# A change to a kernel

A Trainium2 kernel in raw Bass. Each change is traced through the code before it is run; then its result is given, and at the end why.

## The inputs

The reference program's inputs, by name, type and shape:

~~~text
x: float32 [4096, 64]
adj: float32 [4096, 4096]
L0_gnn_W: float32 [64, 64]
L0_gnn_b: float32 [64]
L1_gnn_W: float32 [64, 64]
L1_gnn_b: float32 [64]
L1_gnn_scale: float32 []
L1_gnn_Wq: float32 [64, 64]
L1_gnn_bq: float32 [64]
L1_gnn_scale_q: float32 []
L1_gnn_Wk: float32 [64, 64]
L1_gnn_bk: float32 [64]
L1_gnn_scale_k: float32 []
L1_gnn_att_bias: float32 []
L1_gnn_att_scale: float32 []
L2_gnn_weight: float32 [64, 64]
L2_gnn_bias: float32 [64]
L3_gnn_weight: float32 [64, 64]
L3_gnn_bias: float32 [64]
~~~

## The kernel

This version passes the check below. Parts that the changes do not touch are left out, as marked.

~~~python
import concourse.bass as bass
from concourse import mybir
from contextlib import ExitStack
F32 = mybir.dt.float32
BF16 = mybir.dt.bfloat16
F16 = mybir.dt.float16
U8 = mybir.dt.uint8
I16 = mybir.dt.int16
ALU = mybir.AluOpType
ACT = mybir.ActivationFunctionType
AX = mybir.AxisListType
N = 4096
D = 64
P = 128
T = N // P
BANK = 512
EPS = 1e-5
UNIT = 2 * BANK
# ... lines 19 to 22 left out
TG = T // G
# ... lines 24 to 31 left out
ROWS = D + 3
STRIP = BANK
ST = STRIP // P
NS = N // STRIP
# ... lines 36 to 39 left out
def triangle0(S):
    own, rest = [2 * S, 2 * S + 1], list(range(2 * S + 2, T // 4))
    return rest + own if S else own + rest
def triangle1(S):
    return list(range(2 * S + 2, T // 2)) + [2 * S, 2 * S + 1]
UNITS = ([(S, p) for S in range(NS // 2) for p in triangle0(S)]
         + [(S, p) for S in range(NS // 2) for p in range(T // 4, T // 2)]
         + [(S, p) for S in range(NS // 2, NS) for p in triangle1(S)])
NU = len(UNITS)
N0 = sum(p < T // 4 for S, p in UNITS)
FLIPS = (16, 18)
# ... lines 51 to 70 left out
def mirrored(n):
    S, p = UNITS[n]
    return p >= 2 * S + 2
# ... lines 74 to 85 left out
def graph_layers(nc, x, adj_t, codes, w0_t, b0, w1_t, b1, wq_t, bq, wk_t, bk, scalars, w2, b2, w3, b3, out):
    ctx = ExitStack()
    with ctx:
        def sb(name, shape, dt=F32):
            return ctx.enter_context(nc.sbuf_tensor(name, shape, dt))
        named = {}
        def sem(name):
            if name not in named:
                named[name] = ctx.enter_context(nc.semaphore(name))
            return named[name]
# ... lines 96 to 98 left out
        Y = sb("Y", [P, T, ROWS])
        TA = sb("TA", [P, N])
        TB = sb("TB", [P, N])
        work = sb("work", [P, 12 * SLOT])
        PS = ctx.enter_context(nc.psum_tensor("PS", [P, 8 * BANK], F32))
        def slot(k, n=1):
            return work[:, k * SLOT:(k + n) * SLOT]
        def nodes(ap):
            return ap.rearrange("p (t c) -> p t c", t=T)
        ident = sb("ident", [P, P])
        identh = sb("identh", [P, P], F16)
        wbd = {k: sb(f"wbd_{k}", [P, P]) for k in ("l0", "l1", "q", "k", "w2", "w3")}
        BIASES = ("l0", "l1", "q", "k", "w2", "w3")
        bias = sb("bias", [P, 6, D])
        brem = sb("brem", [P, 6, D])
        bcut = [sb(f"bcut{k}", [P, 6, D], BF16) for k in range(3)]
        brow = sb("brow", [P, 6, D], BF16)
        bones = sb("bones", [P, P], BF16)
        scal = sb("scal", [P, 5])
        esc = sb("esc", [P, 3])
        att_sc = sb("att_sc", [P, 3])
        half_top = sb("half_top", [P, 3])
        top, inv_top = sb("top", [P, 3]), sb("inv_top", [P, 3])
        deg = sb("deg", [P, T])
        ones = sb("ones", [P, 1])
        st = [sb(f"st{k}", [P, T]) for k in range(10)]
        kmask = sb("kmask", [P, 1])
        lscale = sb("lscale", [P, 1])
        tri_above = sb("tri_above", [P, P], BF16)
        tri_rest = sb("tri_rest", [P, P], BF16)
        tm = {k: sb(f"time_{k}", [P, T]) for k in ("h", "q", "k")}
        agg_v, agg_y = sb("agg_v", [P, T]), sb("agg_y", [P, T])
        cen = nodes(slot(10))
        sqr = nodes(slot(11))
        def grp(ap, g):
            return ap[:, g * TG:(g + 1) * TG]
        def over_c(v, g):
            return grp(v, g).unsqueeze(2).broadcast_to([P, TG, D])
        def banks(a, b):
            return PS[:, a * BANK:b * BANK]
        def z_of(first, g):
            return banks(first + 2 * g, first + 2 * g + 2).rearrange("p (t c) -> p t c", t=TG)
        q_hh, q_ll, k_hl = (slot(k).bitcast(F16) for k in range(3))
        HL = nodes(slot(5))
        HBq, HBk = nodes(slot(6)), nodes(slot(7))
        Q2 = slot(8).bitcast(F16).rearrange("p (t s c) -> p t s c", t=T, s=2)
        K2 = slot(9).bitcast(F16).rearrange("p (t s c) -> p t s c", t=T, s=2)
        att = slot(6).rearrange("p (k n) -> p k n", k=2)
        prob = slot(7, 2).rearrange("p (k n) -> p k n", k=4)
        def units_of(first, n):
            return work[:, first * UNIT:(first + n) * UNIT].rearrange("p (k n) -> p k n", k=n)
        root, lnr = units_of(0, ROT), units_of(2, ROT)
# ... lines 151 to 160 stand in the diff
            return ring[:, k, 0:UNIT] if k < RING else Hflat[:, 0:UNIT]
        def far(n):
            k = n % RING2
            return ring[:, k, UNIT:2 * UNIT] if k < RING else Hflat[:, UNIT:2 * UNIT]
        def z_banks(n):
            return banks(4 + 2 * (n % ROT), 6 + 2 * (n % ROT))
        Gn = work[:, 8 * UNIT:8 * UNIT + T * (D + 1)].rearrange("p (t c) -> p t c", t=T)
        mask = slot(4, 2).bitcast(BF16).rearrange("p (k n) -> p k n", k=4)
        made = slot(6, 2).bitcast(U8).rearrange("p (k n) -> p k n", k=MADE)
        code = ring[:, 2:4, :].rearrange("p r n -> p (r n)").bitcast(U8).rearrange("p (k n) -> p k n", k=CODES)
        def pw(q):
            k = (5, 6, 11, 18, 0, 1, 2, 3)[q % CAUGHT]
            return work[:, k * UNIT:(k + 1) * UNIT].bitcast(BF16)
        def part(ap, q):
            a, b = GROUPS[q]
            return ap[:, a:b]
        def over_part(v, q):
            a, b = GROUPS[q]
            return part(v, q).unsqueeze(2).broadcast_to([P, b - a, D])
        def S3(a, b, k):
            at = a // TG * HALF
            v = TB[:, at:at + 3 * HALF // 4].bitcast(BF16).rearrange("p (t s c) -> p t s c", t=TG, s=3)
            return v[:, a % TG:a % TG + b - a, k, :]
        def linear_out(q):
            a, b = GROUPS[q]
            bank = (1, 1, 2)[q]
            return PS[:, bank * BANK:bank * BANK + (b - a) * D].rearrange("p (t c) -> p t c", c=D)
        adj_tiles = adj_t.rearrange("(t p) n -> t p n", p=P)
        code_tiles = codes.rearrange("(t p) n -> t p n", p=P)
        x_nodes = x.rearrange("(t p) c -> p t c", p=P)
        out_nodes = out.rearrange("(t p) c -> p t c", p=P)
        def agg2_col(t):
            t -= max(a for a, b in GROUPS if a <= t)
            return (t // 7) * BANK + (t % 7) * (D + 1)
        def ring0(k):
            return ring[:, k, :] if k < RING else slot(k - RING)
        BEFORE = {"h": 0, "q": G, "k": 2 * G}
        LOADS0 = 16 * (2 * T // RING0)
        LOADS1 = LOADS0 + 16 * (2 * T // RING)
        def LOADS2(k):
            return LOADS1 if k < RING else LOADS0
        block = ctx.enter_context(nc.Block())
        @block.sync
        def _(sp):
            for g in (1, 0):
# ... lines 206 to 243 left out
            for n in range(NU):
                S, p = UNITS[n]
# ... lines 246 to 254 left out
                sp.dma_start(near(n).rearrange("p (q n) -> p q n", q=2),
                             adj_t[p * PAIR:(p + 1) * PAIR, S * STRIP:(S + 1) * STRIP].rearrange("(q p) n -> p q n", p=P))\
                  .then_inc(sem(f"near_loaded{k}"), 16)
                if mirrored(n):
                    sp.dma_start(far(n).rearrange("p (q n) -> p q n", q=ST),
                                 adj_t[S * STRIP:(S + 1) * STRIP, p * PAIR:(p + 1) * PAIR].rearrange("(q p) n -> p q n", p=P))\
# ... lines 261 to 266 left out
            def store_quarter(a):
                t = TG + a * TG // 2
                sp.wait_ge(sem("quarter_ready"), a + 1)
                sp.dma_start(out_nodes[:, t:t + TG // 2], X[:, t:t + TG // 2]).then_inc(sem("stored"), 16)
# ... lines 271 to 286 left out
        def _(pool):
# ... lines 288 to 301 left out
            nc.gpsimd.memset(lscale[0:D, :], -4.0).then_inc(sem("consts_ready"), 1)
            link(nc.gpsimd.memset(kmask[:, :], 0.0))
            link(nc.gpsimd.affine_select(out=kmask[:, :], in_=kmask[:, :], compare_op=ALU.not_equal, fill=KAPPA,
                                         base=-(D + 1), pattern=[[0, 1]], channel_multiplier=1))
            nc.gpsimd.affine_select(out=kmask[:, :], in_=kmask[:, :], compare_op=ALU.not_equal, fill=-KAPPA,
                                    base=-(D + 2), pattern=[[0, 1]], channel_multiplier=1)\
              .then_inc(sem("consts_ready"), 1)
            link(nc.gpsimd.memset(tri_above[:, :], -1.0))
            link(nc.gpsimd.affine_select(out=tri_above[:, :], in_=tri_above[:, :], compare_op=ALU.is_ge, fill=0.0,
                                         base=0, pattern=[[-1, P]], channel_multiplier=1))
            nc.gpsimd.affine_select(out=tri_above[:, :], in_=tri_above[:, :], compare_op=ALU.not_equal, fill=float(MAX_NEIGH),
                                    base=0, pattern=[[-1, P]], channel_multiplier=1).then_inc(sem("consts_ready"), 1)
            link(nc.gpsimd.memset(tri_rest[:, :], -1.0))
            link(nc.gpsimd.affine_select(out=tri_rest[:, :], in_=tri_rest[:, :], compare_op=ALU.is_ge, fill=0.0,
                                         base=0, pattern=[[1, P]], channel_multiplier=-1))
            nc.gpsimd.affine_select(out=tri_rest[:, :], in_=tri_rest[:, :], compare_op=ALU.not_equal,
                                    fill=-1.0 - MAX_NEIGH, base=0, pattern=[[-1, P]], channel_multiplier=1)\
              .then_inc(sem("consts_ready"), 1)
            nc.gpsimd.memset(TB[:, :], 0.0).then_inc(sem("consts_ready"), 1)
            def bias_piece(n):
                if n == 0:
                    pool.wait_ge(sem("biases_loaded"), 16 * 7)
                    link(nc.gpsimd.memset(brow[:, :, :], 0.0))
                if n == 1:
                    link(nc.gpsimd.tensor_copy(bcut[0][:, :, :], bias[:, :, :]))
                if n == 2:
                    link(nc.gpsimd.tensor_tensor(brem[:, :, :], bias[:, :, :], bcut[0][:, :, :], ALU.subtract))
                if n == 3:
                    link(nc.gpsimd.tensor_copy(bcut[1][:, :, :], brem[:, :, :]))
                if n == 4:
                    link(nc.gpsimd.tensor_tensor(bcut[2][:, :, :], brem[:, :, :], bcut[1][:, :, :], ALU.subtract))
                if 5 <= n < 8:
                    k = n - 5
                    nc.gpsimd.tensor_copy(brow[32 * k:32 * k + 1, :, :], bcut[k][32 * k:32 * k + 1, :, :]).then_inc(sem("brow_ready"), 1)
                    pool.wait_ge(sem("brow_ready"), k + 1)
            for n in range(8):
                pool.wait_ge(sem("agg0_done"), 2 * n + 1)
                bias_piece(n)
            for g in range(G):
                pool.wait_ge(sem("q_high"), g + 1)
                nc.gpsimd.tensor_tensor(grp(Q2, g)[:, :, 1, :], grp(HBq, g), grp(Q2, g)[:, :, 0, :], ALU.subtract)\
                  .then_inc(sem("q_low"), 1)
            def add_x1(name, count):
                pool.wait_ge(sem(name), count)
                nc.gpsimd.tensor_tensor(grp(X, 1), grp(X, 1), grp(cen, 1), ALU.add).then_inc(sem("x1_added"), 1)
# ... lines 347 to 355 stand in the diff
                nc.gpsimd.tensor_tensor(part(cen, q), part(Gn, q)[:, :, 0:D], over_part(agg_v, q), ALU.mult)\
                  .then_inc(sem("ball_part"), 1)
            for n in range(NU):
                pool.wait_ge(sem("pair_ready"), n + 1)
                pool.wait_ge(sem(f"near_loaded{n % RING2}"), 16 * (n // RING2 + 1))
                nc.gpsimd.tensor_tensor(near(n), sums(n), near(n), ALU.mult).then_inc(sem("near_ready"), 1)
                if n == 4:
                    add_x1("support_used", 2)
                if n - 1 in FLIPS:
                    sign_rows(FLIPS.index(n - 1))
                if n in (39, 55):
                    tangent_part(0 if n == 39 else 1)
            tangent_part(2)
            for g in range(G):
                pool.wait_ge(sem("ln_centred"), 3 * G + 2 + g)
                pool.wait_ge(sem("biases_loaded"), 16 * 7)
                nc.gpsimd.tensor_tensor(grp(X, g), grp(X, g), bias[:, 5:6, :].broadcast_to([P, TG, D]), ALU.add)\
                  .then_inc(sem("bias3_added"), 1)
        @block.tensor
        def _(pe):
            mm = nc.tensor.matmul
            def add(out_ap, lhsT, rhs, starts=False):
                return mm(out_ap, lhsT, rhs, start=starts, stop=True, skip_group_check=True)
            def to_nodes(rhs, at, dst, b=None):
                for a in range(2):
                    ins = to_nodes_bank(rhs, at, dst, a, b)
                return ins
            def to_nodes_bank(rhs, at, dst, a, b=None):
                if b is not None:
                    bias_rows(b, dst + a)
                for q in range(4):
                    o = banks(dst + a, dst + a + 1).rearrange("p (r b c) -> p b r c", r=2, b=4)
                    ins = mm(o[:, q, :, :], TA[:, at + a * BANK + q * P:at + a * BANK + (q + 1) * P], rhs,
                             start=b is None, stop=True, skip_group_check=True)
                return ins
            def bias_rows(b, bank):
                return mm(banks(bank, bank + 1).rearrange("p (t c) -> p t c", c=D), bones[0:96, :],
                          brow[0:96, b:b + 1, :].broadcast_to([96, BANK // D, D]), start=True, stop=True)
            def flip(src, g, dst):
                for u in range(g * TG // 2, (g + 1) * TG // 2):
                    ins = nc.tensor.transpose(PS[:, dst * BANK + u * P:dst * BANK + (u + 1) * P],
                                              src[:, 2 * u:2 * u + 2, :], ident[:, :])
                return ins
            def linear(w, b, g, dst):
                for a in (2 * g, 2 * g + 1):
                    if b is not None:
                        bias_rows(b, dst + a)
                    for u in range(4 * a, 4 * a + 4):
                        ins = mm(PS[:, dst * BANK + u * P:dst * BANK + (u + 1) * P], TA[:, u * P:(u + 1) * P], w,
# ... lines 405 to 410 left out
            def tile0(h, s, k, loaded, first):
                if first and h == 0 or s == TG:
                    pe.wait_ge(sem("feats0_ready"), 1 + s // TG)
                pe.wait_ge(sem(f"adj_loaded{k}"), loaded)
                for c in range(4):
                    ins = add(PS[D * (c % 2):D * (c % 2) + D, (2 * h + c // 2) * BANK:(2 * h + c // 2 + 1) * BANK],
                              H[:, T - 1 - s % T, :], ring0(k)[:, c * BANK:(c + 1) * BANK], first)
# ... lines 418 to 425 left out
            def counts(k, u, lhsT, starts=False):
                for c in range(2):
                    ins = add(PS[:, (4 + 2 * u + c) * BANK:(5 + 2 * u + c) * BANK], lhsT,
                              mask[:, k, u * UNIT + c * BANK:u * UNIT + (c + 1) * BANK], starts)
# ... lines 430 to 444 left out
            to_nodes(wbd["l0"][:, :], UNIT, 2, 0).then_inc(sem("z0_ready"), 1)
            pe.wait_ge(sem("codes_made"), 4 * T)
            pe.wait_ge(sem("deg_added"), 2 * T)
            for t in range(T):
                ins = mm(PS[:, 7 * BANK + t:7 * BANK + t + 1], TB[:, t * P:(t + 1) * P], ones[:, :], start=True, stop=True)
# ... lines 450 to 465 left out
            def fold(src, half, g, dst):
                o = banks(dst, dst + 2).bitcast(F16)
                for t in range(TG):
                    for r in range(2):
                        ins = nc.tensor.transpose(o[r * D:(r + 1) * D, t * P:(t + 1) * P], src[:, g * TG + t, half, :],
# ... lines 471 to 474 left out
                fold(Q2, 0, g, 4 + 2 * g).then_inc(sem("qhh_ready"), 1)
            for g in range(G):
                pe.wait_ge(sem("q_low"), g + 1)
                pe.wait_ge(sem("qhh_out"), g + 1)
                fold(Q2, 1, g, 4 + 2 * g).then_inc(sem("qll_ready"), 1)
            for g in range(G):
                pe.wait_ge(sem("k_high"), g + 1)
                pe.wait_ge(sem("k_low"), g + 1)
                o = banks(2 * g, 2 * g + 2).bitcast(F16)
                for t in range(TG):
                    ins = nc.tensor.transpose(o[:, t * P:(t + 1) * P], K2[:, g * TG + t, :, :], identh[:, :])
                ins.then_inc(sem("khl_ready"), 1)
            pe.wait_ge(sem("khl_out_a"), 1)
            pe.wait_ge(sem("khl_out_v"), 1)
            pe.wait_ge(sem("qll_out"), G)
            def scores(s, u):
                h, jt = divmod(s, T)
                m = 2 * s + u
                if m >= 2:
                    pe.wait_ge(sem("att_ready"), m - 1)
                for c in range(2):
                    i0 = h * HALF + u * UNIT + c * BANK
                    o = PS[:, (4 + 2 * u + c) * BANK:(5 + 2 * u + c) * BANK]
                    mm(o, k_hl[:, jt * P:(jt + 1) * P], q_hh[:, i0:i0 + BANK], start=True, stop=False)
                    ins = mm(o, k_hl[:, jt * P:(jt + 1) * P], q_ll[:, i0:i0 + BANK], start=False, stop=True)
                ins.then_inc(sem("scores_ready"), 1)
            def gather1(s, u):
                h, jt = divmod(s, T)
                m = 2 * s + u
                pe.wait_ge(sem("prob_ready"), m + 1)
                for c in range(2):
                    ins = add(PS[D * c:D * c + D, (2 * h + u) * BANK:(2 * h + u + 1) * BANK], HL[:, jt, :],
                              prob[:, m % 4, c * BANK:(c + 1) * BANK], jt == 0)
                ins.then_inc(sem("agg1_done"), 1)
            def flip_rows(out, first, end):
                for t in range(first, end):
                    ins = nc.tensor.transpose(out[:, (t - first) * P:(t - first + 1) * P], Zn[:, t, :], ident[:, :])
                return ins
            def first_half1(o):
                if o == 3:
                    pe.wait_ge(sem("sums_out1"), 1)
                    to_nodes(ident[:, :], 0, 0).then_inc(sem("support_ready"), 1)
                if o == 18:
                    pe.wait_ge(sem("support_used"), 1)
                    pe.wait_ge(sem("zn_ready"), 1)
                    flip_rows(PS[0:ROWS, 0:UNIT], 0, TG // 2).then_inc(sem("z_flipped"), 1)
# ... lines 521 to 527 stand in the diff
                scores(s, 1)
                if s == 2 * T - 1:
                    break
                if s:
                    gather1(s - 1, 0)
                    gather1(s - 1, 1)
                if s >= T:
                    first_half1(s - T)
            def second_half2(r):
                pe.wait_ge(sem("zn_ready"), 2)
                pe.wait_ge(sem("far_ready"), mirrors(FLIPS[0] - 1))
                if r:
                    pe.wait_ge(sem("zr_out"), 3)
                flip_rows(PS[0:ROWS, 0:UNIT], TG + r * TG // 2, TG + (r + 1) * TG // 2).then_inc(sem("z_flipped"), 1)
            def scores2(n):
                S, p = UNITS[n]
# ... lines 544 to 550 stand in the diff
                    r = (n - N0) // (TG // 4)
                    pe.wait_ge(sem("zr_out"), 3 + r)
                    pe.wait_ge(sem("zl_out"), 3 + r)
                if n >= ROT:
                    pe.wait_ge(sem("sum_ready"), n - ROT + 1)
                for q in range(2):
                    ins = mm(z_banks(n)[:, q * BANK:(q + 1) * BANK], TA[0:D + 1, (2 * p + q) * P:(2 * p + q + 1) * P],
                             TB[0:D + 1, S * STRIP:(S + 1) * STRIP], start=True, stop=True)
                ins.then_inc(sem("z_ready"), 1)
            def sides2(n):
# ... lines 561 to 572 stand in the diff
                if mirrors(n) == 1:
                    pe.wait_ge(sem("support_out1"), 1)
                else:
                    pe.wait_ge(sem("far_ready"), mirrors(n) - 1)
                if n == N0:
                    pe.wait_ge(sem("zr_out"), 4)
                if visited(n) and not (mirrored(n - 1) and visited(n - 1) == visited(n)):
                    pe.wait_ge(sem(visited(n)[0]), visited(n)[1])
                for i in range(ST):
                    for q in range(2):
                        c = i * PAIR + q * P
                        ins = nc.tensor.transpose(PS[:, c:c + P], sums(n)[:, q * BANK + i * P:q * BANK + (i + 1) * P], ident[:, :])
                ins.then_inc(sem("mirror_ready"), 1)
            def turn(q, src, bank):
                a, b = GROUPS[q]
                for u in range((b - a) // 2):
                    ins = nc.tensor.transpose(PS[:, bank * BANK + u * P:bank * BANK + (u + 1) * P],
                                              src[:, a + 2 * u:a + 2 * u + 2, :], ident[:, :])
                ins.then_inc(sem("turned"), 1)
            def through(q, w, b_row):
                a, b = GROUPS[q]
                bank = (1, 1, 2)[q]
                for u in range((b - a) // 2):
                    if u % 4 == 0 and b_row is not None:
                        bias_rows(b_row, bank + u // 4)
                    ins = mm(PS[:, bank * BANK + u * P:bank * BANK + (u + 1) * P], TA[:, a * D + u * P:a * D + (u + 1) * P], w,
                             start=b_row is None, stop=True, skip_group_check=True)
                ins.then_inc(sem("through"), 1)
            def to_tangent(q):
                pe.wait_ge(sem("tan_ready"), q + 1)
                turn(q, cen, 0)
            def weighted(q):
                pe.wait_ge(sem("turned_out"), 2 * q + 1)
                through(q, wbd["w2"][:, :], 4)
            def to_last(q):
                pe.wait_ge(sem("feats_ready_l3"), q + 1)
                turn(q, cen, 0)
            def weighted_last(q):
                pe.wait_ge(sem("turned_out"), 2 * q + 2)
                through(q, wbd["w3"][:, :], None)
            def last_passage2(n):
                if n not in VISITS:
                    return
                pe.wait_ge(sem("far_ready"), mirrors(n - 1))
                if visited(n - 1):
# ... lines 618 to 634 left out
            def gather2_near(n):
                S, p = UNITS[n]
                pe.wait_ge(sem("near_ready"), n + 1)
                if opens(n) and n:
                    pe.wait_ge(sem("near_out"), segments(n))
                for q in range(2):
                    ins = add(PS[0:D + 1, 2 * BANK:3 * BANK], Zn[:, 2 * p + q, 0:D + 1], near(n)[:, q * BANK:(q + 1) * BANK],
                              opens(n) and q == 0)
                ins.then_inc(sem("agg2_near"), 1)
            def gather2_far(n):
                S, p = UNITS[n]
# ... lines 646 to 648 left out
                for i in range(ST):
                    ins = add(PS[0:D + 1, 3 * BANK:3 * BANK + PAIR], Zn[:, S * ST + i, 0:D + 1], far(n)[:, i * PAIR:(i + 1) * PAIR], i == 0)
                ins.then_inc(sem("agg2_far"), 1)
            def nodes2(q):
                pe.wait_ge(sem("near_out"), segments(COMPLETE[q]))
                for t in range(*GROUPS[q]):
                    ins = mm(PS[:, agg2_col(t):agg2_col(t) + D + 1], GA[0:D + 1, t * P:(t + 1) * P], ident[0:D + 1, 0:D + 1],
# ... lines 656 to 664 left out
            for n in range(1, NU + 2):
# ... lines 666 to 671 left out
                if n == 1:
                    pe.wait_ge(sem("sums_out1"), 2)
                    to_nodes(ident[:, :], 2 * UNIT, 0).then_inc(sem("support_ready"), 1)
# ... lines 675 to 680 left out
                if n in FLIPS:
                    second_half2(FLIPS.index(n))
                last_passage2(n)
            pe.wait_ge(sem("sum_ready"), NU)
            def step3(q):
# ... lines 686 to 689 left out
                for u in range(2):
                    pe.wait_ge(sem("pw_ready_v" if u else "pw_ready_a"), q + 1)
                    b = 4 + 2 * h + u
                    for n in range(3):
                        for c in range(2):
                            ins = add(PS[D * c:D * c + D, b * BANK:(b + 1) * BANK], S3(t, t + 1, n)[:, 0, :],
                                      pw(q)[:, u * UNIT + c * BANK:u * UNIT + (c + 1) * BANK], first and n == 0)
# ... lines 697 to 722 left out
            for a in range(2):
                pe.wait_ge(sem("sums_out3_v" if a else "sums_out3_a"), 1 if a else 2)
                to_nodes_bank(ident[:, :], UNIT, 2, a).then_inc(sem("agg3_nodes"), 1)
        @block.scalar
        def _(act):
# ... lines 728 to 731 left out
            def power_of(name, dst, src, exponent, wait, before=0, groups=range(G)):
# ... lines 733 to 735 left out
                for g in groups:
                    chain[0] += 1
                    act.wait_ge(sem("act_chain"), chain[0])
                    nc.scalar.activation(grp(dst, g), grp(dst, g), ACT.Exp, scale=exponent).then_inc(sem(name), 1)
# ... lines 740 to 744 left out
            def flipped_out(n, g):
                one("flip_out", TA[:, g * UNIT:(g + 1) * UNIT], PS[:, g * UNIT:(g + 1) * UNIT], ACT.Copy, ("flipped", n * G + g + 1))
            one("ln_sq", grp(sqr, 1), grp(cen, 1), ACT.Square, ("ln_centred", 1))
            power_of("ln_sd", st[2], st[1], -0.5, "ln_var", 0, (1,))
            def make_code(h, s, k, at, stored):
                for u in range(2):
# ... lines 751 to 753 left out
                    nc.scalar.activation(made[:, k, u * UNIT:(u + 1) * UNIT], PS[:, (4 + 2 * u) * BANK:(6 + 2 * u) * BANK],
# ... lines 755 to 757 left out
            for h in range(2):
                for k in range(MADE):
# ... lines 760 to 766 left out
                    if h and k == 3:
                        one("sums_out0_a", TA[:, 0:UNIT], PS[:, 0:UNIT], ACT.Copy, ("agg0_done", T))
# ... lines 769 to 774 left out
            def lorentz_squares(tag, first, g):
# ... lines 776 to 780 left out
                nc.scalar.activation(grp(tm[tag], g), z[:, :, 0], ACT.Exp, scale=-1.0).then_inc(sem("point_exp"), 1)
# ... lines 782 to 788 left out
            for g in range(G):
                lorentz_squares("q", 4, g)
            lorentz_squares("k", 0, 0)
            lorentz_root("q")
            lorentz_squares("k", 0, 1)
            def folded_out(name, dst, g, bank, ready):
                one(name, dst[:, g * HALF:(g + 1) * HALF], banks(bank, bank + 2).bitcast(F16), ACT.Copy, (ready, g + 1))
            for tag, src, dst in (("q", HBq, Q2), ("k", HBk, K2)):
                for g in range(G):
                    one(f"{tag}_high", grp(dst, g)[:, :, 0, :], grp(src, g), ACT.Copy, (f"{tag}_point", g + 1))
                if tag == "q":
                    lorentz_root("k")
                    for g in range(G):
                        folded_out("qhh_out", q_hh, g, 4 + 2 * g, "qhh_ready")
            folded_out("khl_out_a", k_hl, 0, 0, "khl_ready")
            act.wait_ge(sem("att_scale_ready"), 1)
            def sigm(s, u):
                m = 2 * s + u
                act.wait_ge(sem("scores_ready"), m + 1)
                if m >= 2:
                    act.wait_ge(sem("prob_ready"), m - 1)
                nc.scalar.activation(att[:, u, :], PS[:, (4 + 2 * u) * BANK:(6 + 2 * u) * BANK], ACT.Sigmoid,
                                     bias=att_sc[:, 2:3], scale=att_sc[:, 1:2]).then_inc(sem("att_ready"), 1)
            def root_of(name, wait, before, g):
                nc.scalar.preload_act_table_set("natural_log_exp_and_others")
                power_of(name, st[2], st[1], -0.5, wait, before, (g,))
            def rows_out(c, src, ready):
                one("zr_out", TB[0:ROWS, c], src, ACT.Copy, ready)
            def first_half1(o):
                if o == 1:
                    one("sums_out1", TA[:, 0:UNIT], PS[:, 0:UNIT], ACT.Copy, ("agg1_done", 2 * T))
                if o == 4:
                    one("sup_sq", grp(sqr, 0), banks(0, 2).rearrange("p (t c) -> p t c", t=TG), ACT.Square, ("support_ready", 1))
                if o == 6:
                    root_of("sup_root", "sup_inner", 0, 0)
                if o == 11:
                    one("ln_sq", grp(sqr, 0), grp(cen, 0), ACT.Square, ("ln_centred", 2 * G + 1))
                if o == 12:
                    root_of("ln_sd", "ln_var", 2 * G, 0)
                if o == 14:
                    one("y_sq", grp(sqr, 0), grp(Y, 0)[:, :, 0:D], ACT.Square, ("feats2_ready", 1))
                if o in (19, 23):
                    r = (o - 19) // 4
                    rows_out(slice(r * UNIT, (r + 1) * UNIT), PS[0:ROWS, 0:UNIT], ("z_flipped", r + 1))
                if o in (20, 24):
# ... lines 834 to 841 stand in the diff
                if s >= T:
                    first_half1(s - T)
            nc.scalar.preload_act_table_set("natural_log_exp_and_others")
            def second_half2(n):
                if n == 2:
                    one("sup_sq", grp(sqr, 1), banks(0, 2).rearrange("p (t c) -> p t c", t=TG), ACT.Square, ("support_ready", 2))
                if n == 4:
                    power_of("sup_root", st[2], st[1], -0.5, "sup_inner", 1, (1,))
                if n == 8:
                    one("ln_sq", grp(sqr, 1), grp(cen, 1), ACT.Square, ("ln_centred", 2 * G + 2))
                if n == 9:
                    power_of("ln_sd", st[2], st[1], -0.5, "ln_var", 2 * G + 1, (1,))
                if n == 10:
                    one("y_sq", grp(sqr, 1), grp(Y, 1)[:, :, 0:D], ACT.Square, ("feats2_ready", 2))
                if n - 1 in FLIPS:
                    r = FLIPS.index(n - 1)
                    rows_out(slice(HALF + r * UNIT, HALF + (r + 1) * UNIT), PS[0:ROWS, 0:UNIT], ("z_flipped", 2 + r + 1))
            def square2(n):
                act.wait_ge(sem("z_ready"), n + 1)
                nc.scalar.activation(root[:, n % ROT, :], z_banks(n), ACT.Square).then_inc(sem("square_ready"), 1)
            def roots2(n):
                act.wait_ge(sem("rest_ready"), n + 1)
                if n >= ROT:
                    act.wait_ge(sem("pair_ready"), n - ROT + 1)
                nc.scalar.activation(lnr[:, n % ROT, :], root[:, n % ROT, :], ACT.Ln).then_inc(sem("lnr_ready"), 1)
                act.wait_ge(sem("lnr_ready"), n + 1)
                if 0 < n < ROTS:
                    act.wait_ge(sem("agg1_done"), 4 * T - 2 + n)
                if n >= ROTS:
                    act.wait_ge(sem("near_ready"), n - ROTS + 1)
                    if mirrored(n - ROTS):
                        act.wait_ge(sem("mirror_ready"), mirrors(n - ROTS))
                nc.scalar.activation(sums(n), lnr[:, n % ROT, :], ACT.Exp, scale=0.5).then_inc(sem("root_ready"), 1)
                nc.scalar.activation(lnr[:, n % ROT, :], lnr[:, n % ROT, :], ACT.Exp, scale=-0.5).then_inc(sem("rin_ready"), 1)
            def arc2(n):
                act.wait_ge(sem("sum_ready"), n + 1)
                nc.scalar.activation(sums(n), sums(n), ACT.Ln).then_inc(sem("tau_ready"), 1)
            def nodes2_out(q):
                a, b = GROUPS[q]
                act.wait_ge(sem("agg2_nodes"), q + 1)
                for t in range(a, b, 7):
                    n = min(7, b - t)
                    nc.scalar.activation(Gn[:, t:t + n, :],
                                         PS[:, agg2_col(t):agg2_col(t) + n * (D + 1)].rearrange("p (t c) -> p t c", t=n),
                                         ACT.Copy).then_inc(sem("agg2_copied"), 1)
            def turned_out(q, k):
                a, b = GROUPS[q]
                one("turned_out", TA[:, a * D:b * D], PS[:, 0:(b - a) * D], ACT.Copy, ("turned", k))
            def z_out(q, k, scale=1.0):
                one("z_out", part(cen, q), linear_out(q), ACT.Copy, ("through", k), scale=scale)
# ... lines 892 to 895 left out
            def part_a(q, k):
                one("part_a", S3(*GROUPS[q], 0), part(cen, q), ACT.Copy, ("z_out", k))
            def part_b(q):
                one("part_b", S3(*GROUPS[q], 1), part(cen, q), ACT.Copy, ("rest_a", q + 1))
            def root_part(name, wait, before, q):
# ... lines 901 to 904 left out
                nc.scalar.activation(part(st[2], q), part(st[2], q), ACT.Exp, scale=-0.5).then_inc(sem(name), 1)
# ... lines 906 to 948 left out
            def last_passage3(q):
# ... lines 950 to 972 left out
                if q == 32:
                    one("part_a", S3(*GROUPS[2], 0), linear_out(2), ACT.Copy, ("through", 6), scale=W_SCALE)
                if q == 34:
                    part_b(2)
                if q == 56:
                    one("sums_out3_a", TA[:, 0:UNIT], PS[:, 4 * BANK:6 * BANK], ACT.Copy, ("agg3_done", 48))
            def power(q):
# ... lines 980 to 984 left out
                nc.scalar.activation(pw(q)[:, 0:UNIT].bitcast(I16), code[:, q % CODES, 0:UNIT], ACT.Copy, scale=BF_STEP)\
# ... lines 986 to 989 left out
            one("sums_out3_a", TA[:, UNIT:UNIT + BANK], banks(6, 7), ACT.Copy, ("agg3_done", 2 * T))
        @block.vector
        def _(dve):
# ... lines 993 to 1084 left out
            def degree0(h, s, k):
                if not (isinstance(s, int) and s == 0):
                    dve.wait_ge(sem("deg_added"), s)
                V.tensor_tensor(TB[:, h * HALF:(h + 1) * HALF], TB[:, h * HALF:(h + 1) * HALF], ring0(k), ALU.add)\
# ... lines 1089 to 1118 left out
            copy_out("sums_out0_v", TA[:, UNIT:2 * UNIT], PS[:, UNIT:2 * UNIT], ("agg0_done", 2 * T))
# ... lines 1120 to 1125 left out
            V.tensor_scalar(deg[:, :], PS[:, 7 * BANK:7 * BANK + T], 1e-8, None, ALU.max).then_inc(sem("deg_out"), 1)
            def lorentz_ratio(tag, scale, ssum, ssq):
# ... lines 1128 to 1136 left out
                for g in range(G):
                    hold(g)
                    chained(g, V.tensor_scalar(grp(tm[tag], g), grp(tm[tag], g), scale, 1.1, ALU.mult, ALU.add))
# ... lines 1140 to 1190 left out
            def product(s, u):
# ... lines 1192 to 1196 left out
                V.tensor_tensor(prob[:, m % 4, :], att[:, u, :], ring[:, s % RING, u * UNIT:(u + 1) * UNIT], ALU.mult)\
# ... lines 1198 to 1234 left out
                chained(g, V.tensor_scalar(grp(sgn, g), grp(ball, g), 0.0, 2.0, ALU.is_ge, ALU.mult))
                hold(g)
                chained(g, V.tensor_scalar(grp(sgn, g), grp(sgn, g), -1.0, None, ALU.add))
                chained(g, V.scalar_tensor_tensor(grp(iball, g), grp(ball, g), -1.0, grp(ball, g), ALU.mult, ALU.max))
                hold(g)
                V.tensor_copy(grp(Zn, g)[:, :, D + 2], grp(sgn, g)).then_inc(sem("zn_parts"), 1)
                chained(g, V.tensor_scalar(grp(iball, g), grp(iball, g), BALL_FLOOR, None, ALU.max))
                hold(g)
                chained(g, V.reciprocal(grp(iball, g), grp(iball, g)))
                V.memset(grp(Zn, g)[:, :, D + 1], 1.0).then_inc(sem("zn_parts"), 1)
                hold(g)
                V.scalar_tensor_tensor(grp(Zn, g)[:, :, D], grp(ysq, g), 1.0, grp(iball, g), ALU.add, ALU.mult)\
                 .then_inc(sem("zn_parts"), 1)
            def rows2(g):
                dve.wait_ge(sem("zn_parts"), 3 * (g + 1))
                V.tensor_tensor(grp(Zn, g)[:, :, 0:D], grp(Y, g)[:, :, 0:D], over_c(iball, g), ALU.mult)\
                 .then_inc(sem("zn_ready"), 1)
            def scaled_rows(c, src, ready):
                dve.wait_ge(sem(ready[0]), ready[1])
                V.tensor_scalar(TA[0:ROWS, c], src, lscale[0:ROWS, 0:1], None, ALU.mult).then_inc(sem("zl_out"), 1)
            def first_half1(o):
                z = banks(0, 2).rearrange("p (t c) -> p t c", t=TG)
                if o == 4:
                    support_norm(0)
                if o == 7:
                    support_point(0, z)
                if o == 8:
                    dve.wait_ge(sem("support_used"), 1)
                    chained(0, V.tensor_tensor(grp(X, 0), grp(X, 0), grp(cen, 0), ALU.add))
                if o == 9:
                    hold(0)
                    mean2(0)
                if o == 10:
                    centre2(0)
                if o == 11:
                    spread2(0)
                if o == 13:
                    feats2(0)
                if o == 14:
                    ball2(0)
                if o == 15:
                    signs2(0)
                if o == 16:
                    rows2(0)
                if o in (19, 23):
                    r = (o - 19) // 4
# ... lines 1281 to 1287 stand in the diff
                if s >= T:
                    first_half1(s - T)
            def second_half2(n):
                if n == 0:
                    copy_out("sums_out1", TA[:, 2 * UNIT:3 * UNIT], PS[:, 2 * BANK:4 * BANK], ("agg1_done", 4 * T))
                if n == 2:
                    copy_out("support_out1", grp(cen, 1), banks(0, 2).rearrange("p (t c) -> p t c", t=TG), ("sup_sq", 2))
                if n == 3:
                    support_norm(1)
                if n == 4:
                    dve.wait_ge(sem("support_out1"), 1)
                    support_point(1, grp(cen, 1))
                if n == 6:
                    dve.wait_ge(sem("x1_added"), 1)
                    mean2(1)
                if n == 7:
                    centre2(1)
                if n == 8:
                    spread2(1)
                if n == 9:
                    feats2(1)
                if n == 10:
                    ball2(1)
                if n == 11:
                    signs2(1)
                if n == 14:
                    rows2(1)
                if n - 1 in FLIPS:
                    r = FLIPS.index(n - 1)
                    c = slice(HALF + r * UNIT, HALF + (r + 1) * UNIT)
                    scaled_rows(c, TB[0:ROWS, c], ("zr_out", 2 + r + 1))
            def coefficients():
                link(V.reciprocal(agg_y[:, :], deg[:, :]))
                link(V.tensor_tensor(agg_y[:, :], agg_y[:, :], iball[:, :], ALU.mult))
                link(V.tensor_scalar(agg_v[:, :], ball[:, :], MIN_NORM, None, ALU.max))
                link(V.tensor_tensor(agg_y[:, :], agg_y[:, :], agg_v[:, :], ALU.mult))
                V.tensor_tensor(agg_v[:, :], agg_y[:, :], ball[:, :], ALU.mult).then_inc(sem("agg_coef"), 1)
            def tangent_dot(q):
                dve.wait_ge(sem("agg2_copied"), COPIES[q])
                link(V.tensor_tensor(part(sqr, q), part(Gn, q)[:, :, 0:D], part(Y, q)[:, :, 0:D], ALU.mult))
            def tangent_scale(q):
                link(V.reduce_sum(part(st[0], q), part(sqr, q), AX.X))
                link(V.scalar_tensor_tensor(part(st[0], q), part(st[0], q), 2.0, part(Gn, q)[:, :, D], ALU.mult, ALU.subtract))
                link(V.tensor_tensor(part(st[0], q), part(st[0], q), part(agg_y, q), ALU.mult))
            def tangent_own(q):
                link(V.tensor_tensor(part(sqr, q), part(Y, q)[:, :, 0:D], over_part(st[0], q), ALU.mult))
# ... lines 1334 to 1449 left out
            def square2(n):
                dve.wait_ge(sem("z_ready"), n + 1)
                link(V.tensor_copy(root[:, n % ROT, :], z_banks(n)))
                V.tensor_tensor(root[:, n % ROT, :], z_banks(n), root[:, n % ROT, :], ALU.mult).then_inc(sem("square_ready"), 1)
            def power(q):
# ... lines 1455 to 1457 left out
                V.tensor_scalar(pw(q)[:, UNIT:2 * UNIT].bitcast(I16), code[:, q % CODES, UNIT:2 * UNIT], BF_STEP, None, ALU.mult)\
# ... lines 1459 to 1463 left out
            def sum2(n):
                dve.wait_ge(sem("root_ready"), n + 1)
                dve.wait_ge(sem("side_ready"), n + 1)
                V.scalar_tensor_tensor(sums(n), z_banks(n), 1.0, sums(n), ALU.max, ALU.add)\
# ... lines 1468 to 1477 left out
            def far2_out(n):
                S, p = UNITS[n]
                at = GA[0:D + 1, p * PAIR:(p + 1) * PAIR]
                got = PS[0:D + 1, 3 * BANK:3 * BANK + PAIR]
                dve.wait_ge(sem("agg2_far"), mirrors(n))
                if S == 0:
# ... lines 1484 to 1486 left out
            def near2_out(n):
                S, p = UNITS[n]
                at = GA[0:D + 1, S * STRIP:(S + 1) * STRIP]
                got = PS[0:D + 1, 2 * BANK:3 * BANK]
                dve.wait_ge(sem("agg2_near"), n + 1)
                if n < N0 and S == 0:
# ... lines 1493 to 1566 left out
            copy_out("sums_out3_v", TA[:, UNIT + BANK:2 * UNIT], banks(7, 8), ("agg3_done", 2 * T))
            dve.wait_ge(sem("bias3_added"), G)
            for a in range(2):
                t = TG + a * TG // 2
                dve.wait_ge(sem("agg3_nodes"), 2 + a)
                V.tensor_tensor(X[:, t:t + TG // 2], X[:, t:t + TG // 2],
# ... lines 1573 to 1603 left out
~~~

## The check

Each version is built for the chip and then run in the instruction-level simulator with its race detector on. The run must end, and the outputs must be finite and agree with the reference within bounds. A version can fail by a data race, a semaphore race, a deadlock, NaN or inf, wrong values, a read of memory that it has not written, or a refusal by the build. The simulator fills memory that was never written with NaN and refuses most reads of bytes that still belong to an earlier tile. The race detector takes semaphore waits and drains, with what follows from them, as order. Queue order serves between TensorE's matmuls and transposes, except in the row-tile case below; on another engine it does not order a compute instruction's write after an earlier compute instruction's read, whatever the distance. It also counts as data races, when nothing orders them, two engines on one PSUM bank and 32-partition quadrant, reads included; two matmuls from different row tiles of one tiling mode into one bank and quadrant; and two Pool instructions in which different Q7 cores both read or both write the same 16 partitions, the cores being counted from each operand's start partition. A wait on an engine's compute instruction covers its earlier compute instructions. Most reads of SBUF or PSUM bytes last written under another tensor's name are refused, padding included.

## Change 1, to the kernel above

~~~diff
--- before.py
+++ after.py
@@ -151,10 +151,13 @@
         def sums(n):
             k = (4, 16, 17)[n % ROTS]
             return work[:, k * UNIT:(k + 1) * UNIT]
+        TOP, LOW = slice(0, ROWS - D), slice(D, ROWS)
         kap_r = slot(3).bitcast(BF16)
         Zn = work[:, 8 * UNIT:8 * UNIT + T * ROWS].rearrange("p (t c) -> p t c", t=T)
         GA = work[:, 12 * UNIT:16 * UNIT]
         kap_l = slot(9).bitcast(BF16)
+        def every_other(ap, odd):
+            return ap.rearrange("r (p q n) -> r p q n", q=2, n=P)[:, :, odd, :]
         Hflat = H[:, :, :].rearrange("p t c -> p (t c)")
         def near(n):
             k = n % RING2
@@ -347,9 +350,15 @@
             def sign_rows(r):
                 c = slice(HALF + r * UNIT, HALF + (r + 1) * UNIT)
                 pool.wait_ge(sem("zr_out"), 2 + r + 1)
-                nc.gpsimd.tensor_copy(kap_l[0:ROWS, c], TB[0:ROWS, c]).then_inc(sem("kap_ready"), 1)
-                nc.gpsimd.tensor_scalar(kap_r[0:ROWS, c], TB[0:ROWS, c], kmask[0:ROWS, 0:1], None, ALU.mult)\
-                  .then_inc(sem("kap_ready"), 1)
+                pool.wait_ge(sem("near_ready"), FLIPS[r] + 2)
+                for odd, rows in ((0, TOP), (1, LOW)):
+                    k = 4 * r + 2 * odd
+                    nc.gpsimd.tensor_copy(every_other(kap_l[rows, c], odd), every_other(TB[LOW, c], odd))\
+                      .then_inc(sem("kap_ready"), 1)
+                    pool.wait_ge(sem("kap_ready"), k + 1)
+                    nc.gpsimd.tensor_scalar(kap_r[rows, c], TB[LOW, c], kmask[LOW, 0:1], None, ALU.mult)\
+                      .then_inc(sem("kap_ready"), 1)
+                    pool.wait_ge(sem("kap_ready"), k + 2)
             def tangent_part(q):
                 pool.wait_ge(sem("agg_coef"), 1)
                 pool.wait_ge(sem("agg2_copied"), COPIES[q])
@@ -521,7 +530,7 @@
                 if o == 22:
                     pe.wait_ge(sem("zr_out"), 1)
                     pe.wait_ge(sem("zl_out"), 1)
-                    pe.wait_ge(sem("kap_l_ready"), 1)
+                    pe.wait_ge(sem("kap_l_ready"), 2)
                     flip_rows(PS[0:ROWS, 0:UNIT], TG // 2, TG).then_inc(sem("z_flipped"), 1)
             for s in range(2 * T):
                 scores(s, 0)
@@ -544,7 +553,7 @@
                 if n == 0:
                     pe.wait_ge(sem("zr_out"), 2)
                     pe.wait_ge(sem("zl_out"), 2)
-                    pe.wait_ge(sem("kap_l_ready"), 2)
+                    pe.wait_ge(sem("kap_l_ready"), 4)
                 if n < ROT:
                     pe.wait_ge(sem("att_ready"), 4 * T - 1 + n)
                 if n in (N0, N0 + TG // 4):
@@ -561,12 +570,12 @@
                 S, p = UNITS[n]
                 pe.wait_ge(sem("square_ready"), n + 1)
                 if n == 0:
-                    pe.wait_ge(sem("kap_r_ready"), 2)
+                    pe.wait_ge(sem("kap_r_ready"), 4)
                 if n in (N0, N0 + TG // 4):
-                    pe.wait_ge(sem("kap_ready"), 2 + 2 * (n - N0) // (TG // 4))
-                for q in range(2):
-                    ins = add(z_banks(n)[:, q * BANK:(q + 1) * BANK], kap_l[0:ROWS, (2 * p + q) * P:(2 * p + q + 1) * P],
-                              kap_r[0:ROWS, S * STRIP:(S + 1) * STRIP])
+                    pe.wait_ge(sem("kap_ready"), 4 + 4 * (n - N0) // (TG // 4))
+                for q, rows in ((0, TOP), (1, LOW)):
+                    ins = add(z_banks(n)[:, q * BANK:(q + 1) * BANK], kap_l[rows, (2 * p + q) * P:(2 * p + q + 1) * P],
+                              kap_r[rows, S * STRIP:(S + 1) * STRIP])
                 ins.then_inc(sem("side_ready"), 1)
             def mirror2(n):
                 pe.wait_ge(sem("pair_ready"), n + 1)
@@ -834,8 +843,9 @@
                     r = (o - 20) // 4
                     c = slice(r * UNIT, (r + 1) * UNIT)
                     act.wait_ge(sem("zr_out"), r + 1)
-                    nc.scalar.activation(kap_r[0:ROWS, c], TB[0:ROWS, c], ACT.Copy, scale=kmask[0:ROWS, 0:1])\
-                      .then_inc(sem("kap_r_ready"), 1)
+                    for rows in (TOP, LOW):
+                        nc.scalar.activation(kap_r[rows, c], TB[LOW, c], ACT.Copy, scale=kmask[LOW, 0:1])\
+                          .then_inc(sem("kap_r_ready"), 1)
             for s in range(2 * T):
                 sigm(s, 0)
                 sigm(s, 1)
@@ -1281,7 +1291,9 @@
                     scaled_rows(slice(r * UNIT, (r + 1) * UNIT), PS[0:ROWS, 0:UNIT], ("zr_out", r + 1))
                 if o in (20, 24):
                     r = (o - 20) // 4
-                    V.tensor_copy(kap_l[0:ROWS, r * UNIT:(r + 1) * UNIT], PS[0:ROWS, 0:UNIT]).then_inc(sem("kap_l_ready"), 1)
+                    for odd, rows in ((0, TOP), (1, LOW)):
+                        V.tensor_copy(every_other(kap_l[rows, r * UNIT:(r + 1) * UNIT], odd), every_other(PS[LOW, 0:UNIT], odd))\
+                         .then_inc(sem("kap_l_ready"), 1)
             for s in range(2 * T):
                 product(s, 0)
                 product(s, 1)
~~~

### Trace

1. The diff, hunk by hunk.
 - Names: `TOP` = rows 0..2, `LOW` = rows 64..66 (ROWS = 67, D = 64). `every_other` picks even or odd 128-column tiles.
 - Pool `sign_rows`: two instructions become four per r. They touch `kap_l` (slot 9), `kap_r` (slot 3), TB and `kmask`, with waits on `near_ready` and `kap_ready`.
 - PE: the `kap_l_ready` waits go from 1 to 2 and from 2 to 4.
 - PE `sides2`: `kap_r_ready` 2 to 4, new `kap_ready` counts, and K falls from 67 rows to 3, q=0 on TOP and q=1 on LOW, banks 4..7.
 - ACT: `kap_r` is written twice per r, from TB[LOW].
 - DVE: `kap_l` is written twice per r, from PS[LOW], banks 0 and 1.

2. Do three rows give the same product? The left-out constants are fixed by use: `slot(9)` as BF16 must hold N = 4096 columns, so a slot is 2048 fp32; G = 2 and TG = 16; UNIT = 1024, HALF = 2048. `kmask` is memset to 0, filled with KAPPA at partition 65 and with -KAPPA at 66. So every old row of `kap_r` outside 65 and 66 was zero. LOW keeps 64 (zero), 65 and 66. The dropped rows contributed only zeros.

3. Do the copies land under the tiles that are read? `"r (p q n) -> r p q n"` with q=2, n=128 over 1024 columns gives p=4. odd=0 goes to TOP (tiles 0, 2, 4, 6), odd=1 to LOW (tiles 1, 3, 5, 7). The reader takes `kap_l[rows, (2*p+q)*P ...]` with q=0 on TOP and q=1 on LOW.
 - n=0, p=0: columns 0..127 of TOP and 128..255 of LOW, both written.
 - n=20: the triangles of S=0..3 have 8+6+4+2 = 20 units, so N0 = 20 and the unit is (0, 8). Columns 2048..2175 of TOP and 2176..2303 of LOW come from r=0 of `sign_rows`, whose slice starts at tile 16, an even one.
 - Last: the triangle of S=7 ends at p=15, tiles 30 and 31, written by r=1.
 `kap_r` is written in full in both row groups, so each S finds its 512 columns. The unwritten halves of `kap_l` meet no read in the printed lines.

4. Is the shift from partition 64 to 0 legal? Input, pointer scalar and output start at 64, 64 and 0, with three channels each. The Trainium skill's page on DVE scalar operands and state counts engine channels from each instruction's start partition, so channel 1 pairs TB row 65 with kmask row 65 and lands in row 1. That page is about DVE. For ACT the Trainium skill does not say it in words, though its operands are likewise a start address plus a channel count. Pool's operands are counted from their own starts by the check's rule. Matmul row 1 then holds KAPPA in `kap_r` and the ones row in `kap_l`; row 2 holds -KAPPA times the signs in `kap_r` and the signs in `kap_l`, the same pairing as in LOW. DVE reads PSUM and writes bf16 to SBUF, which is allowed. Pool touches only SBUF.

5. ACT and DVE counts. At o=20 DVE increments `kap_l_ready` twice (1, 2); at o=24 twice more (3, 4). PE at o=22 waits for 2 before `flip_rows(PS[0:ROWS, 0:UNIT], ...)` overwrites the source, so both reads have ended. Could an increment of r=1 meet the wait for 2? No: r=1 follows `zr_out` 2, which needs `z_flipped` 2, which PE posts after that wait. At n=0 PE waits for 4. `kap_r_ready` gets 2+2, and `sides2(0)` waits for 4. TB[LOW] is written by `zr_out` r+1, which ACT awaits, and DVE has passed `scaled_rows`, which awaits it as well.

6. Pool counts. k = 4r + 2·odd.
 - r=0: copy, wait 1; scale, wait 2; copy, wait 3; scale, wait 4.
 - r=1: waits 5, 6, 7, 8.
 Each wait equals the number of increments issued so far. PE at n=20 waits for 4 + 0 = 4, and at n=24 for 4 + 4·4//4 = 8. The old expression gave 2 and 4, the totals of two instructions per r.

7. Do different Q7 cores meet on one group? An operand starting at 64 puts core 0 on partitions 64..79, where a full-height operand such as `near(n)` uses core 4. The instruction before `sign_rows` is the `near_ready` product of n=17 or n=19. The new wait is `FLIPS[r] + 2` = 18 or 20, exactly that product's increment, and it covers all earlier Pool work. The four instructions then have a wait after each, including TOP against LOW writes. The last (4 or 8) stands before the next full-height `near` product. `add_x1` runs at n=4 and `tangent_part` at 39 and 55, so neither falls between. Within one instruction every operand is on core 0. Closed.

8. Can the new wait deadlock? `near_ready` 18 is produced by an instruction already issued on the same queue, whose waits (`pair_ready` 18, `near_loaded`) were passed. `zr_out` 3 comes from ACT's `second_half2(17)`, after PE's flip at n=16. That flip needs `far_ready` and `zn_ready`, not `kap_ready`. PE first wants `kap_ready` at `sides2(20)`, while Pool's first block needs pair 18 and its second pair 20, both before unit 20. No cycle.

9. Row tiles in `sides2`. K=3 at partition 0 is row tile 0, at 64 row tile 64, one tiling mode, unordered as tiles. Their outputs are `z_banks(n)[:, q*BANK...]`: n even gives banks 4 and 5, n odd 6 and 7. TOP always goes to 4 or 6, LOW to 5 or 7, so two row tiles never share a bank.
 The start matmul has K=65, a taller mode, and is moreover separated: `sides2` waits for `square_ready` n+1, which follows `z_ready` n+1. Its start set the bits across all 128 partitions, so the K=3 matmuls accumulate. The reuse of the bank by `scores2(n+2)` waits for `sum_ready`, which follows `side_ready`.

10. Does `side_ready`, attached only to q=1, cover q=0 in the other row tile? The Trainium skill's TensorE page says concurrent matmuls of packed tiles start and end in program order, and calls a single increment on the last one sound. The check also lets a wait on an instruction cover earlier ones. So `sum2` cannot meet the q=0 write in bank 4.

11. Overwrites. Every new access to slots 3 and 9, TB and PS lies inside the region that the old instruction of the same queue position touched, and the printed waits on its count were raised to the new totals. Waits in left-out lines cannot be inspected.

12. Weighing. Values, parities, counts, core order and bank split all close. The riskiest new accesses are the Pool reads and writes starting at partition 64 beside full-height products, closed by `pool.wait_ge(sem("near_ready"), FLIPS[r] + 2)` and the `kap_ready` waits. Next are the two row tiles, closed by the separate banks per q. The forecast is that the version will pass, with a small remainder for left-out users of the changed semaphores.

Verdict before the run: it passes the check (chance of passing: 88 in 100).

### Result

The version passed the check. It also gave the right result on a Trainium2 chip.

## Why change 1 passed

A near version failed with a data race:

~~~text
RaceCondition: Serialization hazard (Pool instruction with Q7 core 4 reading SBUF partitions 64-79 then Pool instruction with Q7 core 0 reading SBUF partitions 64-79): the earlier instruction is Pool instruction #57 and engine Pool is only synchronized with Pool instructions through #54 when the current instruction issues; two Q7 cores both reading, or both writing, the same 16 SBUF partitions at the same time can corrupt data and hang the Pool engine (seen on trn2 hardware). Make the Pool engine wait for the earlier instruction's completion before it issues the current one.
Earlier instruction:
[cut]
~~~

From that version to this one:

~~~diff
--- before.py
+++ after.py
@@ -351,9 +351,13 @@
                 c = slice(HALF + r * UNIT, HALF + (r + 1) * UNIT)
                 pool.wait_ge(sem("zr_out"), 2 + r + 1)
+                pool.wait_ge(sem("near_ready"), FLIPS[r] + 2)
                 for odd, rows in ((0, TOP), (1, LOW)):
+                    k = 4 * r + 2 * odd
                     nc.gpsimd.tensor_copy(every_other(kap_l[rows, c], odd), every_other(TB[LOW, c], odd))\
                       .then_inc(sem("kap_ready"), 1)
+                    pool.wait_ge(sem("kap_ready"), k + 1)
                     nc.gpsimd.tensor_scalar(kap_r[rows, c], TB[LOW, c], kmask[LOW, 0:1], None, ALU.mult)\
                       .then_inc(sem("kap_ready"), 1)
+                    pool.wait_ge(sem("kap_ready"), k + 2)
             def tangent_part(q):
                 pool.wait_ge(sem("agg_coef"), 1)
~~~

The place most easily broken is Pool's `sign_rows`. Its inputs now start at partition 64 (`LOW` is 64 to 66), and by the settled rule the Q7 cores count from the operand's start. Core 0 therefore reads `TB[LOW, c]` and `kmask[LOW, 0:1]` in the group 64-79. The full-height product just before it, `nc.gpsimd.tensor_tensor(near(n), sums(n), near(n), ALU.mult)`, reads that group with core 4.

The entry is guarded by `pool.wait_ge(sem("near_ready"), FLIPS[r] + 2)`: 18 for n=17 and 20 for n=19, exactly the increment of the product just issued.

The near version lacks this line. Its message names core 4 reading 64-79, then core 0 reading 64-79, with Pool synchronized only through #54 while the earlier instruction is #57. The earlier one is likely the n=17 product and the later one likely the first `tensor_copy` of `sign_rows`. The rule that two cores must not both read or both write the same 16 partitions comes from the check's text and the message.

The near version also lacks the `kap_ready` waits. The last of each call (4, then 8) orders core 0's work before the next full-height product. The near version's message reports only the entry side, so the exit side without its wait was not tested on its own. The three earlier waits of each call separate instructions whose operands are all on core 0, so the core rule does not ask for them.

The trace in hindsight. Step 7 decided it: it placed core 0 on 64-79 against core 4 of the full-height product and matched waits 18 and 20 to `near_ready`. The near version's message confirms the entry hazard it named. Recounted: N0 = 8+6+4+2 = 20, `kap_ready` waits 1 to 8 on Pool, 4 and 8 on PE.



Step 4 left the partition shift on ACT open, and step 11 left waits in unprinted lines open. The simulator pass and the right result on the chip answer both for this kernel as run. Slot size and G rested on inference from left-out lines; their use in the printed lines agrees with them.

To carry over. When a Pool instruction is narrowed to an operand that starts at a partition other than 0, recount its Q7 cores from that start and look for a completion wait between it and each full-height Pool neighbour, before and after.
